# A change to a kernel

A Trainium2 kernel in raw Bass. Each change is traced through the code before it is run; then its result is given, and at the end why.

## The inputs

From the reference program:

~~~python
kernel_name = 'mk_gnn_ffn_d1_gnn_r32_6dbdd2'
~~~

The reference program's inputs, by name, type and shape:

~~~text
x: float32 [625, 512]
src: int32 [20000]
dst: int32 [20000]
edge_attr_8: float32 [20000, 8]
edge_attr_8_n2: float32 [20000, 8]
L0_gnn_Wqkv: float32 [512, 1536]
L0_gnn_bqkv: float32 [1536]
L0_gnn_Wo: float32 [512, 512]
L0_gnn_bo: float32 [512]
L0_gnn_ln1_g: float32 [512]
L0_gnn_ln1_b: float32 [512]
L0_gnn_W1: float32 [512, 2048]
L0_gnn_b1: float32 [2048]
L0_gnn_W2: float32 [2048, 512]
L0_gnn_b2: float32 [512]
L0_gnn_ln2_g: float32 [512]
L0_gnn_ln2_b: float32 [512]
L0_ffn_gate_w: float32 [8, 512]
L0_ffn_biases: float32 [8]
L0_ffn_w1: float32 [8, 512, 1024]
L0_ffn_w3: float32 [8, 512, 1024]
L0_ffn_w2: float32 [8, 1024, 512]
L0_ffn_sw1: float32 [512, 1024]
L0_ffn_sw3: float32 [512, 1024]
L0_ffn_sw2: float32 [1024, 512]
~~~

## The kernel

This version passes the check below. Parts that the changes do not touch are left out, as marked.

~~~python
from contextlib import ExitStack
import concourse.bass as bass
from concourse import mybir
P = 128
F32 = mybir.dt.float32
I32 = mybir.dt.int32
U32 = mybir.dt.uint32
F32R = mybir.dt.float32r
ALU = mybir.AluOpType
ACT = mybir.ActivationFunctionType
AX = mybir.AxisListType
N = 625
D = 512
DC = D // P
H = 8
DH = D // H
NE = 20000
FF = 4 * D
HID = 1024
HC = HID // P
EX = 8
NT = -(-N // P)
# ... lines 23 to 28 stand in the diff
BPT = P // BN
CT = 5
CHUNK = CT * P
EP, EJ = 125, NE // 125
REC = 2 + H
BIG = 1e30
TINY = 2.0 ** -64
STAGES = 6
UW = 256
UM = UW // P
UNITS = HID // UW
SLOT = 4096
CB = 2
CAP = CB * P
# ... lines 43 to 48 stand in the diff
def program(nc, x, src, dst, edge_attr_8, edge_attr_8_n2, Wqkv, bqkv, Wo, bo, ln1_g, ln1_b, W1, b1, W2, b2,
            ln2_g, ln2_b, gate_w, biases, w1, w3, w2, sw1, sw3, sw2, out):
    with ExitStack() as ctx:
        def sb(name, shape, dt=F32):
            return ctx.enter_context(nc.sbuf_tensor(name, shape, dt))
        semaphores = {}
        def sem(name):
            if name not in semaphores:
                semaphores[name] = ctx.enter_context(nc.semaphore(name))
            return semaphores[name]
        w_hi = sb("weights_hi", [P, 4 * SLOT])
        xs = sb("xs", [P, NT, D])
        hT = sb("hT", [P, DC, NP])
        vs = sb("vs", [P, NT, D])
        iota_n = sb("iota_n", [P, NP])
        ident = sb("ident", [P, P])
        ones = sb("ones", [P, P])
        below = sb("below", [P, P])
        small = sb("small", [P, 64])
        gate_sb = sb("gate", [P, 80])
        tab_f = sb("tab_f", [1, 3 * NB + 1])
        tab = sb("tab", [1, 2 * NB + 1], I32)
        most = sb("most", [1, 1], I32)
# ... lines 72 to 79 stand in the diff
        def two_slots(stage, name, n=2 * SLOT):
            return (memory(stage, f"weights_lo_{name}", [P, n]), memory(stage, f"work_{name}", [P, 12 * NP]))
        def all_slots(w_lo):
            return [w[:, i * SLOT:(i + 1) * SLOT] for w, n in ((w_lo, 2), (w_hi, 4)) for i in range(n)]
        with ExitStack() as graph_layer:
            wo = memory(graph_layer, "wo", [P, DC, D])
            with ExitStack() as attention_part:
                big = memory(attention_part, "big", [P, 16, NP])
# ... lines 88 to 94 stand in the diff
            work = memory(graph_layer, "work_ff", [P, 12 * NP])
            feed_forward(nc, sem, x, bo, ln2_g, ln2_b, b1, b2, wo, w_hi, xs, hT, vs, work, small, ident, psum)
        with ExitStack() as stage:
            w_lo, work = memory(stage, "weights_lo_shared", [P, 2 * SLOT]), memory(stage, "gate_work", [P, 1300])
            routing(nc, sem, w_in, gate_w, biases, w1, w3, w2, sw1, sw3, sw2, rows_d, all_slots(w_lo), xs, hT,
                    vs, work, gate_sb, iota_n, below, ones, most, small, ident, psum)
        experts_routed(nc, sem, w_in, w1, w3, w2, rows_d, y_d, out, all_slots(w_hi), xs, hT, vs, gate_sb, most, ident,
                       psum)
        with ExitStack() as stage:
            big = memory(stage, "big_all", [P, 16, NP])
            w_lo, work = two_slots(stage, "all")
            experts_all(nc, sem, w_in, w1, w3, w2, out, all_slots(w_lo), big, xs, hT, work, gate_sb, most, psum)
class Order:
    def __init__(self, eng, sem, base=0):
        self.eng, self.sem, self.base, self.n = eng, sem, base, 0
    def done(self, ins):
        ins.then_inc(self.sem, 1)
        self.n += 1
    def wait(self):
        self.eng.wait_ge(self.sem, self.base + self.n)
    def link(self, ins):
# ... lines 116 to 122 stand in the diff
    blk = free[:, 3 * EJ:4 * EJ]
    near = free[:, 4 * EJ:(4 + H) * EJ]
    path = free[:, (4 + H) * EJ:(4 + 2 * H) * EJ]
    rec = free[:, (4 + 2 * H) * EJ:(4 + 2 * H + REC) * EJ].rearrange("p (j c) -> p j c", c=REC)
    eq = w_hi[0:EP, 0:EJ * NB].rearrange("p (j b) -> p j b", b=NB)
    pos = w_hi[0:EP, EJ * NB:2 * EJ * NB].rearrange("p (j b) -> p j b", b=NB)
    rest_lo = w_lo[:, DC * 3 * D:]
# ... lines 130 to 133 left out
    zeros = rest_lo[:, 4 * EJ:4 * EJ + D]
    ends_t = small[0:2 * NB, 60:61]
    loaded, consts, edge_own, edge_turned, stored, tabled, poolown, eq_used = map(
        sem, ("edge_loaded", "edge_consts", "edge_own", "edge_turned", "edge_stored", "edge_tabled", "edge_poolown",
              "eq_used"))
    wqkv = w_lo[:, 0:DC * 3 * D].rearrange("p (c n) -> p c n", c=DC)
    w1 = w_hi[:, 0:DC * FF].rearrange("p (c n) -> p c n", c=DC)
    w2 = w_hi[:, 2 * SLOT:2 * SLOT + DC * FF].rearrange("p (c n) -> p c n", n=D)
    g1 = work[:, 0:D]
    s1 = work[:, D:2 * D]
    bv = work[:, 2 * D:3 * D]
    hrow = [work[:, (3 + i) * D:(4 + i) * D] for i in range(2)]
    stage = [work[:, (6 + i) * NP:(7 + i) * NP] for i in range(STAGES)]
    eps = small[:, 0:1]
    bqk_row = work[0:2 * DC, 5 * D:5 * D + P]
    bqk = small[:, 1:9]
    std = small[:, 10:15]
    rstd = small[:, 15:20]
# ... lines 152 to 160 stand in the diff
    scale = float(D) ** -0.5
# ... lines 162 to 171 stand in the diff
            sp.dma_start(wqkv, Wqkv.rearrange("(c p) n -> p c n", p=P)).then_inc(wqkv_in, 16)
            sp.dma_start(ints[:, 0, :], src.rearrange("(p j) -> p j", j=EJ)).then_inc(loaded, 16)
            sp.dma_start(ints[:, 1, :], dst.rearrange("(p j) -> p j", j=EJ)).then_inc(loaded, 16)
            sp.dma_start(near, edge_attr_8.rearrange("(p j) h -> p (j h)", j=EJ)).then_inc(loaded, 16)
            sp.dma_start(path, edge_attr_8_n2.rearrange("(p j) h -> p (j h)", j=EJ)).then_inc(loaded, 16)
# ... lines 177 to 183 stand in the diff
                         rec.rearrange("p j c -> p (j c)")).then_inc(stored, 16)
            sp.wait_ge(eq_used, 1)
            sp.dma_start(w1, W1.rearrange("(c p) n -> p c n", p=P)).then_inc(later_in, 16)
            sp.dma_start(w2, W2.rearrange("(c p) n -> p c n", p=P)).then_inc(later_in, 16)
            for i, (h, t) in enumerate(pairs):
                done = s_act if i % 2 == 0 else s_dve
                sp.wait_ge(done, i // 2 + 1)
                sp.dma_start(logits_d[t * BPT:(t + 1) * BPT, h, :, :].rearrange("b l s -> b l s"),
                             stage[i % STAGES]).then_inc(s_out[i % STAGES], 16)
# ... lines 193 to 199 stand in the diff
            pool.memset(xs[:, NT - 1, :], 0.0).then_inc(zeroed, 1)
            pool.memset(ident[:, :], 0.0).then_inc(poolown, 1)
            pool.memset(pad, 0.0).then_inc(poolown, 1)
            pool.memset(below[:, :], 1.0).then_inc(poolown, 1)
            pool.wait_ge(poolown, 3)
            pool.affine_select(out=ident[:, :], in_=ident[:, :], compare_op=ALU.not_equal, fill=1.0, base=0,
                               pattern=[[-1, P]], channel_multiplier=1).then_inc(consts, 1)
            pool.iota(iota_n[:, :], [[1, NP]], base=0, channel_multiplier=0, **exact).then_inc(consts, 1)
            pool.iota(e_up, [[1, EJ]], base=1, channel_multiplier=EJ, **exact).then_inc(consts, 1)
            pool.iota(e_down, [[-1, EJ]], base=NE, channel_multiplier=-EJ, **exact).then_inc(consts, 1)
            pool.memset(ones[:, :], 1.0).then_inc(consts, 1)
            pool.memset(pad.rearrange("p (t c) -> p t c", c=REC)[:, :, 1:2], -1.0).then_inc(consts, 2)
            pool.memset(zeros, 0.0).then_inc(consts, 1)
            pool.affine_select(out=below[:, :], in_=below[:, :], compare_op=ALU.is_gt, fill=0.0, base=0,
                               pattern=[[1, P]], channel_multiplier=-1).then_inc(consts, 1)
        @block.vector
        def _(dve):
# ... lines 217 to 225 stand in the diff
                    o.done(dve.bn_aggr(mv[:, t, :], stats[:, t, :]))
                o.wait()
                dve.wait_ge(stds, norm + 1)
                o.link(dve.reciprocal(rstd, std))
                if norm == 0:
                    for t in range(NT):
                        o.done(dve.tensor_scalar(xs[:, t, :], xs[:, t, :], mv[:, t, 0:1], rstd[:, t:t + 1],
                                                 ALU.subtract, ALU.mult))
                    o.wait()
            dve.wait_ge(vec_in, 64)
            dve.wait_ge(bqk_turned, 1)
            dve.tensor_scalar(bqk[:, 0:DC], psum[7][:, 0:DC], scale, None, ALU.mult).then_inc(bqk_ready, 1)
            dve.tensor_copy(bqk[:, DC:2 * DC], psum[7][:, DC:2 * DC]).then_inc(bqk_ready, 1)
            for t in range(NT):
                r = hrow[t % 2]
                if t >= 2:
                    dve.wait_ge(turned, t - 1)
                o.link(dve.scalar_tensor_tensor(out=r, in0=xs[:, t, :], scalar=mv[:, t, 0:1], in1=g1,
                                                op0=ALU.subtract, op1=ALU.mult))
                dve.scalar_tensor_tensor(out=r, in0=r, scalar=rstd[:, t:t + 1], in1=s1, op0=ALU.mult,
                                         op1=ALU.add).then_inc(rows, 1)
# ... lines 247 to 250 left out
            oe.done(dve.tensor_tensor(rec[:, :, 2:REC], near.rearrange("p (j h) -> p j h", h=H),
                                      path.rearrange("p (j h) -> p j h", h=H), ALU.add))
            oe.link(dve.tensor_scalar(blk_i, ints[:, 1, :], BN.bit_length() - 1, None, ALU.arith_shift_right))
            oe.link(dve.tensor_copy(blk, blk_i))
# ... lines 255 to 262 left out
            for t in range(NT):
                dve.wait_ge(v_ps, t + 1)
                dve.tensor_tensor(vs[:, t, :], psum[4 + t % 2][:, :], bv, ALU.add).then_inc(v_sb, 1)
# ... lines 266 to 273 left out
            dve.tensor_copy(tab[0:1, :], tab_f[0:1, 0:2 * NB + 1]).then_inc(tabled, 1)
            for i in range(1, len(pairs), 2):
                dve.wait_ge(s_ps, i + 1)
# ... lines 277 to 282 left out
        def _(act):
            for norm in range(2):
                act.wait_ge(own, 1 + 10 + 16 * norm)
                act.activation(std, mv[:, :, 1], ACT.Sqrt, bias=eps).then_inc(stds, 1)
            for t in range(NT):
                act.wait_ge(turned, t + 1)
                act.activation(hT[:, :, t * P:(t + 1) * P], psum[t % 2][:, :].rearrange("p (c n) -> p c n", c=DC),
                               ACT.Copy).then_inc(moved, 1)
            act.wait_ge(bqk_ready, 2)
            for m in range(2 * DC):
                for half in range(2):
                    i = 2 * m + half
                    act.wait_ge(qk_ps, i + 1)
                    act.activation(big[:, m, half * HALF:(half + 1) * HALF], psum[i % 4][:, 0:HALF], ACT.Identity,
                                   bias=bqk[:, m:m + 1], scale=scale if m < DC else 1.0).then_inc(qk_sb, 1)
            for i in range(0, len(pairs), 2):
                act.wait_ge(s_ps, i + 1)
# ... lines 300 to 303 left out
                act.activation(stage[i % STAGES][:, HALF:NP], b[:, 0:HALF], ACT.Copy).then_inc(s_act, 1)
        @block.tensor
        def _(pe):
            pe.wait_ge(consts, 9)
            pe.wait_ge(vec_in, 64)
            pe.transpose(psum[7][:, 0:2 * DC], bqk_row, ident[0:2 * DC, 0:2 * DC]).then_inc(bqk_turned, 1)
            for t in range(NT):
                pe.wait_ge(rows, t + 1)
                if t >= 2:
                    pe.wait_ge(moved, t - 1)
# ... lines 314 to 316 left out
                last.then_inc(turned, 1)
            pe.wait_ge(moved, NT)
            pe.wait_ge(wqkv_in, 16)
            for m in range(2 * DC):
                for half in range(2):
                    i = 2 * m + half
                    if i >= 4:
                        pe.wait_ge(qk_sb, i - 3)
# ... lines 325 to 327 left out
                    last.then_inc(qk_ps, 1)
            for t in range(NT):
                if t >= 2:
                    pe.wait_ge(v_sb, t - 1)
# ... lines 332 to 334 left out
                last.then_inc(v_ps, 1)
            pe.wait_ge(edge_own, 10)
            pe.transpose(psum[6][0:2 * NB, 0:EP], ends, ident[0:EP, 0:EP]).then_inc(edge_turned, 1)
# ... lines 338 to 340 left out
            pe.wait_ge(qk_sb, 4 * DC)
            pe.wait_ge(v_sb, NT)
            for i, (h, t) in enumerate(pairs):
# ... lines 344 to 346 left out
                if i >= 4:
                    pe.wait_ge(s_act if i % 2 == 0 else s_dve, i // 2 - 1)
# ... lines 349 to 352 left out
                last.then_inc(s_ps, 1)
def attention(nc, sem, rec_d, logits_d, big, hT, vs, iota_n, ident, ones, tab, small, psum):
    with ExitStack() as stage:
# ... lines 356 to 359 left out
        R = sb("bias_exp", [P, CT, P])
        Rhi, Rlo = ([sb(f"bias_exp_{name}{i}", [P, CT, P], F32R) for i in range(2)] for name in ("hi", "lo"))
        onehot = [sb(f"onehot{i}", [P, CT, NP], F32R) for i in range(2)]
        S = [sb(f"logits{i}", [P, NP]) for i in range(2)]
# ... lines 364 to 370 left out
        attention_blocks(nc, sem, rec_d, logits_d, big, hT, vs, iota_n, ident, ones, tab, small, psum,
                         X, R, Rhi, Rlo, onehot, S, L, PR, XM, rec, miss, minus_big, diag)
def attention_blocks(nc, sem, rec_d, logits_d, big, hT, vs, iota_n, ident, ones, tab, small, psum,
# ... lines 374 to 381 left out
    (consts, poolown, x_ready, xm_ready, xm_turned, own, diag_ready, rep_ready, d_done, r_ready, oh_ready,
     l_ready, g_ready, e_ready, inv_ready, p_ready, p_turned, pt_ready, o_ready, o_moved, w_ready, rhi_ready, rlo_ready, last_oh_ready) = map(sem, (
# ... lines 384 to 391 left out
    with nc.Block() as block:
# ... lines 393 to 427 left out
        def _(pool):
            longest = pool.value_load(tab[0:1, 2 * NB:2 * NB + 1], min_val=-NE, max_val=NE)
            with pool.If(longest < CHUNK + 1):
# ... lines 431 to 433 left out
                def biases(b, k, came):
# ... lines 435 to 441 left out
                    pool.tensor_tensor(m, m, m, ALU.mult).then_inc(poolown, 1)
# ... lines 443 to 447 left out
                    pool.tensor_tensor(X[k % 2].rearrange("p t (h d) -> p t h d", h=H),
                                       rec[k % 2][:, :, 2:REC].unsqueeze(3).broadcast_to([P, CT, H, BN]),
                                       m.unsqueeze(2).broadcast_to([P, CT, H, BN]), ALU.add).then_inc(x_ready, 1)
# ... lines 451 to 475 left out
        def _(dve):
            longest = dve.value_load(tab[0:1, 2 * NB:2 * NB + 1], min_val=-NE, max_val=NE)
            with dve.If(longest < CHUNK + 1):
# ... lines 479 to 489 left out
                def diagonal(b, k):
# ... lines 491 to 493 left out
                    dve.tensor_scalar(diag, ident[:, :], worst, -BIG / 10, ALU.mult, ALU.max).then_inc(diag_ready, 1)
# ... lines 495 to 498 left out
                def weights(b, k):
# ... lines 500 to 502 left out
                    dve.tensor_tensor_reduce(PR[:, 0:HALF], lo[:, 0:HALF], L[:, 0:HALF], 1.0, 1e-37, ALU.mult, ALU.add,
                                             total).then_inc(own, 1)
                    wait_past(dve, own, 2 * b + 1)
                    dve.tensor_tensor_reduce(PR[:, HALF:NP], hi[:, 0:HALF], L[:, HALF:NP], 1.0, total, ALU.mult,
                                             ALU.add, guard).then_inc(own, 1)
                    wait_past(dve, own, 2 * b + 2)
                    dve.reciprocal(inv, guard).then_inc(inv_ready, 1)
                def guards(b, k, came, further, came_on):
# ... lines 511 to 514 left out
                    dve.tensor_tensor_reduce(L, L, S[k % 2], -1.0, 3e38, ALU.add, ALU.min, nguard).then_inc(g_ready, 1)
# ... lines 516 to 552 left out
        def _(act):
            longest = act.value_load(tab[0:1, 2 * NB:2 * NB + 1], min_val=-NE, max_val=NE)
            with act.If(longest < CHUNK + 1):
# ... lines 556 to 573 left out
                def norm(b):
# ... lines 575 to 605 left out
        def _(pe):
            longest = pe.value_load(tab[0:1, 2 * NB:2 * NB + 1], min_val=-NE, max_val=NE)
            with pe.If(longest < CHUNK + 1):
                def turn_largest(b, k):
                    wait_past(pe, xm_ready, b + 1)
                    wait_past(pe, d_done, b)
                    pe.transpose(psT, XM[:, k % 2, :], ident[:, :]).then_inc(xm_turned, 1)
                def spread(b):
                    wait_past(pe, diag_ready, b + 1)
                    pe.matmul(psM, ones[:, :], diag, start=True, stop=True).then_inc(rep_ready, 1)
# ... lines 616 to 668 left out
def feed_forward(nc, sem, x, bo, ln2_g, ln2_b, b1, b2, wo, w_hi, xs, hT, vs, work, small, ident, psum):
    with ExitStack() as stage:
# ... lines 671 to 679 left out
        feed_forward_units(nc, sem, x, bo, ln2_g, ln2_b, b1, b2, wo, w_hi, xs, hT, vs, work, small, ident, psum,
                           rows_T, w1s, w2s, hid, h32)
def feed_forward_units(nc, sem, x, bo, ln2_g, ln2_b, b1, b2, wo, w_hi, xs, hT, vs, work, small, ident, psum,
                       rows_T, w1s, w2s, hid, h32):
    w1 = w_hi[:, 0:DC * FF].rearrange("p (c n) -> p c n", c=DC)
    w2 = w_hi[:, 2 * SLOT:2 * SLOT + DC * FF].rearrange("p (c n) -> p c n", n=D)
    g2, s2, bo_r, b2_r = (work[:, i * D:(i + 1) * D] for i in range(4))
    xin = work[:, 5 * D:10 * D].rearrange("p (t n) -> p t n", t=NT)
    hrow = [work[:, (10 + i) * D:(11 + i) * D] for i in range(2)]
    b1_row = work[0:FF // P, 12 * D:12 * D + P]
    b1c = vs[:, 0, 0:FF // P]
    eps = small[:, 0:1]
    std = small[:, 10:15]
    rstd = small[:, 15:20]
    mv = small[:, 20:30].rearrange("p (t c) -> p t c", c=2)
    stats = small[:, 30:60].rearrange("p (t c) -> p t c", c=6)
# ... lines 696 to 698 left out
    (vec_in, x_in, zeroed, own, stds, rows, turned, moved, rows_lo, o_ps, b1_turned, b1_ready, split_hi, split_lo, u_ps,
     u_sb, h_hi, h_lo, y_ps, y_sb, eps_set) = map(sem, (
# ... lines 701 to 703 left out
    with nc.Block() as block:
        @block.sync
        def _(sp):
            for to, vec in ((g2, ln2_g), (s2, ln2_b), (bo_r, bo), (b2_r, b2)):
                sp.dma_start(to, vec.rearrange("(a n) -> a n", a=1).broadcast_to([P, D])).then_inc(vec_in, 16)
            sp.dma_start(b1_row, b1.rearrange("(m p) -> m p", p=P)).then_inc(vec_in, 16)
# ... lines 710 to 716 stand in the diff
        @block.vector
        def _(dve):
            def weights_lo(m):
                dve.wait_ge(split_hi, 2 * m + 1)
                dve.tensor_tensor(w1s[m % 2][1], w1[:, :, m * P:(m + 1) * P], w1s[m % 2][0], ALU.subtract)\
                   .then_inc(split_lo, 1)
                dve.wait_ge(split_hi, 2 * m + 2)
                dve.tensor_tensor(w2s[m % 4][1], w2[:, m, :], w2s[m % 4][0], ALU.subtract).then_inc(split_lo, 1)
            o = Order(dve, own)
            dve.memset(eps, EPS).then_inc(eps_set, 1)
            weights_lo(0)
            def low_rows(t):
                dve.wait_ge(moved, t + 1)
# ... lines 730 to 732 left out
            def row(t):
                r = hrow[t % 2]
                dve.wait_ge(stds, t + 1)
                o.link(dve.reciprocal(rstd[:, t:t + 1], std[:, t:t + 1]))
                if t >= 2:
                    dve.wait_ge(turned, t - 1)
                o.link(dve.scalar_tensor_tensor(out=r, in0=xs[:, t, :], scalar=mv[:, t, 0:1], in1=g2,
                                                op0=ALU.subtract, op1=ALU.mult))
                dve.scalar_tensor_tensor(out=r, in0=r, scalar=rstd[:, t:t + 1], in1=s2, op0=ALU.mult,
                                         op1=ALU.add).then_inc(rows, 1)
            dve.wait_ge(vec_in, 80)
            for t in range(NT):
                o.done(dve.tensor_tensor(xs[:, t, :], xs[:, t, :], bo_r, ALU.add))
            o.wait()
            for t in range(NT):
                dve.wait_ge(o_ps, t + 1)
                dve.tensor_tensor(xs[:, t, :], xs[:, t, :], psum[t % 2][:, :], ALU.add).then_inc(h1_ready, 1)
                dve.wait_ge(h1_ready, t + 1)
                o.link(dve.bn_stats(stats[:, t, :], xs[:, t, :]))
# ... lines 752 to 760 left out
            dve.tensor_copy(b1c, psum[7][:, 0:MC]).then_inc(b1_ready, 1)
            for m in range(MC):
                if m + 1 < MC:
                    weights_lo(m + 1)
                dve.wait_ge(h_hi, m + 1)
# ... lines 766 to 772 stand in the diff
                dve.wait_ge(y_ps, t + 1)
                dve.tensor_tensor(xs[:, t, :], xs[:, t, :], psum[t][:, :], ALU.add).then_inc(y_sb, 1)
        @block.scalar
        def _(act):
            def weights_hi(m):
# ... lines 778 to 783 left out
            for t in range(NT + 1):
                if t < NT:
                    act.wait_ge(mv_ready, t + 1)
                    act.activation(std[:, t:t + 1], mv[:, t, 1:2], ACT.Sqrt, bias=eps).then_inc(stds, 1)
                if t:
                    act.wait_ge(turned, t)
                    act.activation(rows_T[0][:, :, (t - 1) * P:t * P],
                                   psum[2 + (t - 1) % 2][:, :].rearrange("p (c n) -> p c n", c=DC), ACT.Copy)\
                       .then_inc(moved, 1)
# ... lines 793 to 806 left out
        def _(pe):
            passes = ((0, 0), (0, 1), (1, 0))
            def turn(t):
                pe.wait_ge(rows, t + 1)
# ... lines 811 to 815 left out
                last.then_inc(turned, 1)
# ... lines 817 to 825 left out
            pe.wait_ge(vec_in, 80)
            pe.transpose(psum[7][:, 0:MC], b1_row, ident[0:MC, 0:MC]).then_inc(b1_turned, 1)
# ... lines 828 to 855 left out
def routing(nc, sem, w_in, gate_w, biases, w1, w3, w2, sw1, sw3, sw2, rows_d, slots, xs, hT, vs, work, gate_sb, iota_n,
            below, ones, most, small, ident, psum):
    with ExitStack() as stage:
# ... lines 859 to 868 left out
        routing_units(nc, sem, w_in, gate_w, biases, w1, w3, w2, sw1, sw3, sw2, rows_d, slots, xs, hT, vs, work,
                      gate_sb, iota_n, below, ones, most, small, ident, psum, rows_T, w1s, w3s, w2s, hid, h32, gated)
def routing_units(nc, sem, w_in, gate_w, biases, w1, w3, w2, sw1, sw3, sw2, rows_d, slots, xs, hT, vs, work, gate_sb,
                  iota_n, below, ones, most, small, ident, psum, rows_T, w1s, w3s, w2s, hid, h32, gated):
    gate_row = work[0:EX, 0:D]
    bias_r = work[:, D:D + EX]
    gate_t = work[:, D + 8:D + 8 + DC * EX].rearrange("p (c e) -> p c e", c=DC)
    names = gate_views(gate_sb)
    gates, prob, slot_i = names["gates"], names["prob"], names["slot_i"]
    sc, sbias, top, topb, pick0, pick1, cum, tot, base, picked = (
        work[:, D + 40 + 40 * i:D + 80 + 40 * i].rearrange("p (t e) -> p t e", t=NT) for i in range(10))
    idx = work[:, D + 600:D + 640].bitcast(U32).rearrange("p (t e) -> p t e", t=NT)
    idx_f = work[:, D + 640:D + 680].rearrange("p (t e) -> p t e", t=NT)
    psums = work[:, D + 680:D + 685]
    first_slot = work[:, D + 688:D + 696]
# ... lines 884 to 889 stand in the diff
    rstd = small[:, 15:20]
    mv = small[:, 20:30].rearrange("p (t c) -> p t c", c=2)
    stats = small[:, 30:60].rearrange("p (t c) -> p t c", c=6)
    (vec_in, own, stds, rows, turned, moved, gate_turned, sc_ps, best, exp_out, a_ps, a_sb, b_sb, y_ps, y_sb,
     picks_ready, cum_ps, slots_ready, scattered) = map(sem, (
         "ro_vec_in", "ro_own", "ro_stds", "ro_rows", "ro_turned", "ro_moved", "gate_turned", "sc_ps", "best",
# ... lines 896 to 902 stand in the diff
    def unit(n, a, m):
        return a[:, m, :] if n == 2 else a[:, :, m * P:(m + 1) * P]
    def split(n, m):
        return w2s[m % 4] if n == 2 else (w1s, w3s)[n][m % 2]
    up_bank = psum[NT:8]
    gate_ps, score_ps = psum[7][:, HALF:HALF + DC * EX], psum[NT - 1][:, 0:NT * EX]
    cum_bank, tot_bank = (psum[7][:, HALF + i * NT * EX:HALF + (i + 1) * NT * EX] for i in range(2))
    with nc.Block() as block:
        @block.sync
        def _(sp):
            sp.dma_start(gate_row, gate_w).then_inc(vec_in, 16)
            sp.dma_start(bias_r, biases.rearrange("(a n) -> a n", a=1).broadcast_to([P, EX])).then_inc(vec_in, 16)
            for u in range(UNITS):
                for n, (to, frm) in enumerate(shared):
                    cut = (slice(None), slice(u * UM, (u + 1) * UM)) if n == 2 else \
                        (slice(None), slice(None), slice(u * UW, (u + 1) * UW))
                    sp.dma_start(to[cut], frm[cut]).then_inc(shared_in[u], 16)
            for to, frm in expert_parts(slots, 3, w1[0], w3[0], w2[0]):
# ... lines 921 to 935 stand in the diff
            o = Order(dve, own)
            for t in range(NT):
                o.done(dve.bn_stats(stats[:, t, :], xs[:, t, :]))
            o.wait()
            for t in range(NT):
                o.done(dve.bn_aggr(mv[:, t, :], stats[:, t, :]))
            dve.wait_ge(stds, 1)
            o.link(dve.reciprocal(rstd, std))
            for t in range(NT):
                dve.tensor_scalar(vs[:, t, :], xs[:, t, :], mv[:, t, 0:1], rstd[:, t:t + 1], ALU.subtract,
                                  ALU.mult).then_inc(rows, 1)
            dve.wait_ge(gate_turned, 1)
            o.link(dve.tensor_copy(gate_t, gate_ps.rearrange("p (c e) -> p c e", c=DC)))
            for t in range(NT):
                dve.wait_ge(rows_hi, t + 1)
                cut = slice(t * P, (t + 1) * P)
                dve.tensor_tensor(rows_T[1][:, :, cut], hT[:, :, cut], rows_T[0][:, :, cut], ALU.subtract)\
# ... lines 953 to 957 left out
            def hidden(m, half):
# ... lines 959 to 963 left out
                dve.tensor_tensor(h32[m % 2][:, half * HALF:(half + 1) * HALF], gated[i % 2],
                                  up_bank[(2 * i + 1) % 3][:, 0:HALF], ALU.mult).then_inc(b_sb, 1)
# ... lines 966 to 989 left out
            for k, pick in enumerate((pick0, pick1)):
                o.done(dve.tensor_tensor(pick, iota_n[:, 0:EX].unsqueeze(1).broadcast_to([P, NT, EX]),
                                         idx_f[:, :, k:k + 1].broadcast_to([P, NT, EX]), ALU.is_equal))
            o.wait()
            dve.tensor_tensor(picked, pick0, pick1, ALU.add).then_inc(picks_ready, 1)
# ... lines 995 to 997 left out
            o.link(dve.tensor_scalar(prob, prob, 1.0, None, ALU.add))
            o.link(dve.reciprocal(prob, prob))
            o.link(dve.tensor_reduce(psums, prob, AX.X, ALU.add))
            o.link(dve.reciprocal(psums, psums))
            o.link(dve.tensor_tensor(prob, prob, psums.unsqueeze(2).broadcast_to([P, NT, 2]), ALU.mult))
            dve.wait_ge(cum_ps, 1)
            o.done(dve.memset(base[:, 0, :], 0.0))
            o.done(dve.tensor_scalar(first_slot, iota_n[:, 0:EX], float(CAP), None, ALU.mult))
# ... lines 1006 to 1008 left out
            dve.sem_inc(counts_taken, 1)
            chunk(3)
            for t in range(1, NT):
                o.link(dve.tensor_tensor(base[:, t, :], base[:, t - 1, :], tot[:, t - 1, :], ALU.add))
            chunk(4)
            o.link(dve.tensor_tensor(count, base[:, NT - 1, :], tot[:, NT - 1, :], ALU.add))
            o.link(dve.tensor_reduce(most_f, count, AX.X, ALU.max))
            o.done(dve.tensor_copy(most[0:1, 0:1], most_f[0:1, :]))
            o.link(dve.tensor_tensor(cum, cum, base, ALU.add))
            o.link(dve.tensor_tensor(cum, cum, first_slot.unsqueeze(1).broadcast_to([P, NT, EX]), ALU.add))
# ... lines 1019 to 1024 stand in the diff
            o.link(dve.tensor_tensor(gates, pick1, prob[:, :, 1:2].broadcast_to([P, NT, EX]), ALU.mult))
            o.done(dve.tensor_tensor(gates, gates, weighed, ALU.add))
            chunk(6)
            chunk(7)
            for t in range(NT):
                dve.wait_ge(y_ps, t + 1)
                dve.tensor_tensor(xs[:, t, :], xs[:, t, :], psum[t][:, :], ALU.add).then_inc(y_sb, 1)
        @block.scalar
        def _(act):
            act.wait_ge(own, 2 * NT)
            act.activation(std, mv[:, :, 1], ACT.Sqrt, bias=eps).then_inc(stds, 1)
            for t in range(NT):
                cut = slice(t * P, (t + 1) * P)
                act.wait_ge(turned, t + 1)
                act.activation(hT[:, :, cut], psum[2 + t % 2][:, :].rearrange("p (c n) -> p c n", c=DC),
                               ACT.Copy).then_inc(moved, 1)
                act.wait_ge(moved, t + 1)
                act.activation(rows_T[0][:, :, cut], hT[:, :, cut], ACT.Copy).then_inc(rows_hi, 1)
# ... lines 1043 to 1066 left out
        def _(pe):
            pe.wait_ge(vec_in, 32)
# ... lines 1069 to 1072 left out
            for t in range(NT):
                pe.wait_ge(rows, t + 1)
                if t >= 2:
                    pe.wait_ge(moved, t - 1)
# ... lines 1077 to 1079 left out
                last.then_inc(turned, 1)
            passes = ((0, 0), (0, 1), (1, 0))
            pe.wait_ge(rows_lo, NT)
            def up(m):
                for half in range(2):
                    for n in range(2):
                        k = 4 * m + 2 * half + n
                        if k == 14:
                            pe.wait_ge(counts_taken, 1)
# ... lines 1089 to 1107 left out
            pe.wait_ge(own, 2 * NT + 2)
# ... lines 1109 to 1114 left out
            for m in range(1, HC):
                up(m)
                if m == 1:
                    pe.wait_ge(own, 2 * NT + 3)
# ... lines 1119 to 1129 left out
def gate_views(gate_sb):
    return dict(gates=gate_sb[:, 0:NT * EX].rearrange("p (t e) -> p t e", t=NT),
                prob=gate_sb[:, 40:50].rearrange("p (t k) -> p t k", t=NT),
                slot_i=gate_sb[:, 60:70].bitcast(I32).rearrange("p (k t) -> p k t", k=2))
# ... lines 1134 to 1139 left out
def experts_routed(nc, sem, w_in, w1, w3, w2, rows_d, y_d, out, slots, xs, hT, vs, gate_sb, most, ident, psum):
    with ExitStack() as stage:
# ... lines 1142 to 1153 left out
        routed_units(nc, sem, w_in, w1, w3, w2, rows_d, y_d, out, slots, xs, hT, vs, gate_sb, most, ident, psum,
                     w1s, w3s, w2s, xT, hid, h32, gated, y_st)
def routed_units(nc, sem, w_in, w1, w3, w2, rows_d, y_d, out, slots, xs, hT, vs, gate_sb, most, ident, psum,
                 w1s, w3s, w2s, xT, hid, h32, gated, y_st):
    names = gate_views(gate_sb)
    prob, slot_i = names["prob"], names["slot_i"]
    got = (hT.rearrange("p c n -> p (c n)").rearrange("p (t n) -> p t n", t=NT), vs)
# ... lines 1161 to 1164 left out
    (x_turned, x_hi, x_lo, w_hi_ready, w_lo_ready, a_ps, a_sb, b_sb, h_hi, h_lo, y_ps, y_sb, sums,
     stored) = map(sem, (
         "xe_turned", "xe_hi", "xe_lo", "w_hi_ready", "w_lo_ready", "re_a_ps", "re_a_sb", "re_b_sb",
         "h_hi", "h_lo", "re_y_ps", "re_y_sb", "re_sums", "re_stored"))
    x_in = [sem(f"xe_in{i}") for i in range(2)]
# ... lines 1170 to 1178 left out
    with nc.Block() as block:
        @block.sync
        def _(sp):
            fullest = sp.value_load(most[0:1, 0:1], min_val=0, max_val=NP)
            with sp.If(fullest < CAP + 1):
                def number(v):
                    return v if isinstance(v, int) else sp.snap(v)
                def x_rows(first, k):
                    sp.dma_start(xrow[k], rows_d[bass.ds(first, CAP), :].rearrange("(b p) n -> p b n", p=P))\
                      .then_inc(x_in[k], 16)
                def store(first, blk):
                    sp.dma_start(y_d[bass.ds(first, P), :], y_st[blk]).then_inc(y_out[blk], 16)
                def expert(e, k, last):
                    next_e, x_first = number(e + 1), number((e + 2) * CAP)
                    split = [number((e * UNITS + u) * 3 + 3) for u in range(UNITS)]
                    y_first = [number((e - 1) * CAP + blk * P) for blk in range(CB)]
# ... lines 1195 to 1215 left out
                x_rows(CAP, 1)
                pair(0)
                with sp.Fori(1, PAIRS - 1) as j:
                    pair(j)
                pair(PAIRS - 1, True)
                for blk in range(CB):
# ... lines 1222 to 1231 stand in the diff
            with pool.If(fullest < CAP + 1):
# ... lines 1233 to 1243 stand in the diff
            fullest = dve.value_load(most[0:1, 0:1], min_val=0, max_val=NP)
            with dve.If(fullest < CAP + 1):
                def weights_lo(v, u, n):
                    to = ((w1s, w3s)[n][u % 2] if n < 2 else w2s[u])
                    wait_past(dve, w_hi_ready, v * 3 + (n + 1))
# ... lines 1249 to 1256 left out
                def hidden(v, u, m):
# ... lines 1258 to 1260 left out
                    dve.tensor_tensor(h32[u % 2][:, m, :], gated[m], psum[2 * m + 1][:, 0:CAP], ALU.mult)\
# ... lines 1262 to 1293 left out
                for t in range(NT):
                    n = P if t < NT - 1 else LAST
                    dve.wait_ge(got_in[t], 32)
                    for k in range(2):
                        if k:
                            dve.wait_ge(sums, 2 * t + 1)
                        dve.scalar_tensor_tensor(out=xs[0:n, t, :], in0=got[k][0:n, t, :],
                                                 scalar=prob[0:n, t, k:k + 1], in1=xs[0:n, t, :], op0=ALU.mult,
                                                 op1=ALU.add).then_inc(sums, 1)
        @block.scalar
        def _(act):
            fullest = act.value_load(most[0:1, 0:1], min_val=0, max_val=NP)
            with act.If(fullest < CAP + 1):
# ... lines 1307 to 1318 left out
                def gate(v, m):
                    wait_past(act, a_ps, v * UM + (m + 1))
                    wait_past(act, b_sb, v * UM + (m + 1 - UM))
                    act.activation(gated[m], psum[2 * m][:, 0:CAP], ACT.Silu).then_inc(a_sb, 1)
# ... lines 1323 to 1345 left out
        def _(pe):
            fullest = pe.value_load(most[0:1, 0:1], min_val=0, max_val=NP)
            with pe.If(fullest < CAP + 1):
                passes = ((0, 0), (0, 1), (1, 0))
                def turn(e, k, j):
                    wait_past(pe, x_in[k], j * 16 + 16)
# ... lines 1352 to 1402 left out
def experts_all(nc, sem, w_in, w1, w3, w2, out, slots, big, xs, hT, work, gate_sb, most, psum):
    gates = gate_views(gate_sb)["gates"]
    gated = [work[:, 6 * D + i * HALF:6 * D + (i + 1) * HALF] for i in range(2)]
    (a_ps, a_sb, b_sb, y_ps, y_sb, stored) = map(sem, (
        "re_a_ps", "re_a_sb", "re_b_sb", "re_y_ps", "re_y_sb", "re_stored"))
    with nc.Block() as block:
        @block.sync
        def _(sp):
            fullest = sp.value_load(most[0:1, 0:1], min_val=0, max_val=NP)
            with sp.If(fullest > CAP):
# ... lines 1413 to 1423 left out
                full, rest = node_tiles(out)
                sp.wait_ge(y_sb, NT * EX)
                sp.dma_start(full, xs[:, 0:NT - 1, :]).then_inc(stored, 16)
                sp.dma_start(rest, xs[0:LAST, NT - 1, :]).then_inc(stored, 16)
                sp.wait_ge(stored, 32)
        @block.vector
        def _(dve):
            fullest = dve.value_load(most[0:1, 0:1], min_val=0, max_val=NP)
            with dve.If(fullest > CAP):
                def expert(e, k):
                    for m in range(HC):
                        for half in range(2):
# ... lines 1436 to 1438 left out
                            dve.tensor_tensor(big[:, HC * k + m, half * HALF:(half + 1) * HALF], gated[i % 2],
                                              psum[2 * (i % 2) + 1][:, 0:HALF], ALU.mult).then_inc(b_sb, 1)
                    for t in range(NT):
                        wait_past(dve, y_ps, e * NT + (t + 1))
                        wait_past(dve, y_sb, e * NT + (t + 1 - NT))
                        dve.scalar_tensor_tensor(out=xs[:, t, :], in0=psum[4 + t % 2][:, :],
                                                 scalar=gates[:, t, bass.ds(e, 1)], in1=xs[:, t, :],
                                                 op0=ALU.mult, op1=ALU.add).then_inc(y_sb, 1)
# ... lines 1447 to 1494 left out
def attention_any(nc, sem, rec_d, logits_d, big, hT, vs, iota_n, ident, ones, tab, small, psum):
    with ExitStack() as stage:
# ... lines 1497 to 1499 left out
        attention_chunks(nc, sem, rec_d, logits_d, big, hT, vs, iota_n, ident, ones, tab, small, psum,
# ... lines 1501 to 1504 left out
def attention_chunks(nc, sem, rec_d, logits_d, big, hT, vs, iota_n, ident, ones, tab, small, psum,
# ... lines 1506 to 1522 left out
    with nc.Block() as block:
# ... lines 1524 to 1542 left out
        def _(pool):
            longest = pool.value_load(tab[0:1, 2 * NB:2 * NB + 1], min_val=-NE, max_val=NE)
            with pool.If(longest > CHUNK):
                pool.memset(minus_big, -BIG).then_inc(consts, 1)
                pool.memset(zeros, 0.0).then_inc(consts, 1)
                pool.memset(tiny, TINY).then_inc(consts, 1)
                pool.wait_ge(consts, 3)
                with pool.Fori(0, NB) as b:
                    for sweep in range(2):
                        with pool.Fori(0, NCH) as c:
# ... lines 1553 to 1558 left out
                            pool.tensor_tensor(miss, miss, miss, ALU.mult).then_inc(poolown, 1)
                            pool.wait_ge(poolown, v * 3 + 2)
                            pool.tensor_tensor(miss, miss, minus_big.unsqueeze(1).broadcast_to([P, CT, BN]),
                                               ALU.mult).then_inc(poolown, 1)
# ... lines 1563 to 1568 left out
        def _(dve):
            longest = dve.value_load(tab[0:1, 2 * NB:2 * NB + 1], min_val=-NE, max_val=NE)
            with dve.If(longest > CHUNK):
# ... lines 1572 to 1574 left out
                with dve.Fori(0, NB) as b:
                    dve.wait_ge(xm_turned, b + 1)
                    dve.memset(XM[:, 0, :], -BIG).then_inc(own, 1)
                    with dve.Fori(0, NCH) as c:
# ... lines 1579 to 1581 left out
                        dve.wait_ge(own, u + 1)
                        dve.tensor_reduce(XM[:, 1, :], X.rearrange("p t m -> p m t"), AX.X, ALU.max).then_inc(own, 1)
                        dve.wait_ge(own, u + 2)
                        dve.tensor_tensor(XM[:, 0, :], XM[:, 0, :], XM[:, 1, :], ALU.max).then_inc(own, 1)
                        dve.wait_ge(own, u + 3)
# ... lines 1587 to 1591 left out
                    dve.tensor_scalar(diag, ident[:, :], worst, -BIG / 10, ALU.mult, ALU.max).then_inc(diag_ready, 1)
# ... lines 1593 to 1606 left out
                    dve.tensor_tensor(L, L, S, ALU.add).then_inc(own, 1)
                    dve.wait_ge(own, b * (2 * NCH + 4) + (2 * NCH + 2))
# ... lines 1609 to 1611 left out
                    dve.tensor_tensor_reduce(PR[:, 0:HALF], lo[:, 0:HALF], L[:, 0:HALF], 1.0, 0.0, ALU.mult, ALU.add,
                                             total).then_inc(own, 1)
                    dve.wait_ge(own, b * (2 * NCH + 4) + (2 * NCH + 3))
                    dve.tensor_tensor_reduce(PR[:, HALF:NP], hi[:, 0:HALF], L[:, HALF:NP], 1.0, total, ALU.mult,
                                             ALU.add, guard).then_inc(own, 1)
                    dve.wait_ge(own, b * (2 * NCH + 4) + (2 * NCH + 4))
# ... lines 1618 to 1655 left out
        def _(pe):
            longest = pe.value_load(tab[0:1, 2 * NB:2 * NB + 1], min_val=-NE, max_val=NE)
            with pe.If(longest > CHUNK):
# ... lines 1659 to 1661 left out
                with pe.Fori(0, NT) as j:
                    with pe.Fori(0, BPT) as k:
                        b = j * BPT + k
                        pe.wait_ge(xm_ready, b + 1)
                        pe.transpose(psT, XM[:, 0, :], ident[:, :]).then_inc(xm_turned, 1)
                        pe.wait_ge(diag_ready, b + 1)
                        pe.matmul(psM, ones[:, :], diag, start=True, stop=True).then_inc(rep_ready, 1)
# ... lines 1669 to 1716 left out
~~~

## The check

Each version is built for the chip and then run in the instruction-level simulator with its race detector on. The run must end, and the outputs must be finite and agree with the reference within bounds. A version can fail by a data race, a semaphore race, a deadlock, NaN or inf, wrong values, a read of memory that it has not written, or a refusal by the build. The simulator fills memory that was never written with NaN and refuses most reads of bytes that still belong to an earlier tile.

## Change 1, to the kernel above

~~~diff
--- before.py
+++ after.py
@@ -23,6 +23,9 @@
 NP = NT * P
 HALF = NP // 2
 LAST = N - (NT - 1) * P
+EVEN = LAST // 16 * 16
+LAST_CUTS = ((0, EVEN), (EVEN, LAST))
+SPARE = P - LAST + 1
 EPS = 1e-5
 BN = P // H
 NB = NP // BN
@@ -43,6 +46,8 @@
 def node_tiles(ap):
     full = ap[0:(NT - 1) * P, :].rearrange("(t p) n -> p t n", p=P)
     return full, ap[(NT - 1) * P:N, :]
+def row_cuts(t):
+    return ((0, P),) if t < NT - 1 else LAST_CUTS
 def wait_past(eng, sem, value):
     if not isinstance(value, int) or value > 0:
         eng.wait_ge(sem, value)
@@ -72,8 +77,8 @@
         psum = [ctx.enter_context(nc.psum_tensor(f"ps{i}", [P, 512], F32)) for i in range(8)]
         logits_d = nc.dram_tensor("logits_scratch", [NB, H, BN, NP], F32, kind="Internal").ap()
         rec_d = nc.dram_tensor("record_scratch", [NE + CHUNK, REC], F32, kind="Internal").ap()
-        rows_d = nc.dram_tensor("slot_rows", [EX * CAP, D], F32, kind="Internal").ap()
-        y_d = nc.dram_tensor("slot_results", [EX * CAP, D], F32, kind="Internal").ap()
+        rows_d = nc.dram_tensor("slot_rows", [EX * CAP + SPARE, D], F32, kind="Internal").ap()
+        y_d = nc.dram_tensor("slot_results", [EX * CAP + SPARE, D], F32, kind="Internal").ap()
         w_in = [sem(f"w_in{i}") for i in range(2)]
         def memory(stage, name, shape):
             return stage.enter_context(nc.sbuf_tensor(name, shape, F32))
@@ -88,7 +93,7 @@
                 with ExitStack() as stage:
                     w_lo, work = two_slots(stage, "before", DC * 3 * D + 4 * EJ + D)
                     projections(nc, sem, src, dst, edge_attr_8, edge_attr_8_n2, x, Wqkv, bqkv, Wo, W1, W2, ln1_g, ln1_b,
-                                rec_d, rows_d, logits_d, wo, w_lo, w_hi, big, xs, hT, vs, work, small, tab_f, tab,
+                                rec_d, rows_d, y_d, logits_d, wo, w_lo, w_hi, big, xs, hT, vs, work, small, tab_f, tab,
                                 iota_n, ident, ones, below, psum)
                 attention(nc, sem, rec_d, logits_d, big, hT, vs, iota_n, ident, ones, tab, small, psum)
                 attention_any(nc, sem, rec_d, logits_d, big, hT, vs, iota_n, ident, ones, tab, small, psum)
@@ -116,7 +121,7 @@
         self.done(ins)
         self.wait()
 def projections(nc, sem, src, dst, edge_attr_8, edge_attr_8_n2, x, Wqkv, bqkv, Wo, W1, W2, ln1_g, ln1_b, rec_d,
-                rows_d, logits_d, wo, w_lo, w_hi, big, xs, hT, vs, work, small, tab_f, tab, iota_n, ident, ones, below, psum):
+                rows_d, y_d, logits_d, wo, w_lo, w_hi, big, xs, hT, vs, work, small, tab_f, tab, iota_n, ident, ones, below, psum):
     free = big.rearrange("p a n -> p (a n)")[0:EP, 8 * NP:16 * NP]
     ints = free[:, 0:2 * EJ].bitcast(I32).rearrange("p (a j) -> p a j", a=2)
     blk_i = free[:, 2 * EJ:3 * EJ].bitcast(I32)
@@ -152,9 +157,10 @@
     mv = small[:, 20:30].rearrange("p (t c) -> p t c", c=2)
     stats = small[:, 30:60].rearrange("p (t c) -> p t c", c=6)
     pairs = [(h, t) for t in range(NT) for h in range(H)]
-    (x_in, vec_in, wqkv_in, later_in, zeroed, own, stds, rows, turned, moved, qk_ps, qk_sb, v_ps, v_sb, s_ps, s_act,
+    x_in = [sem(f"x_in{t}") for t in range(NT)]
+    (vec_in, wqkv_in, later_in, zeroed, own, stds, rows, turned, moved, qk_ps, qk_sb, v_ps, v_sb, s_ps, s_act,
      s_dve, bqk_ready) = map(sem, (
-        "x_in", "vec_in", "wqkv_in", "later_in", "tail_zeroed", "ln_own", "ln_stds", "h_rows", "h_turned", "h_moved",
+        "vec_in", "wqkv_in", "later_in", "tail_zeroed", "ln_own", "ln_stds", "h_rows", "h_turned", "h_moved",
         "qk_ps", "qk_sb", "v_ps", "v_sb", "s_ps", "s_act", "s_dve", "bqk_ready"))
     s_out = [sem(f"s_out{i}") for i in range(STAGES)]
     bqk_turned = sem("bqk_turned")
@@ -162,10 +168,12 @@
     with nc.Block() as block:
         @block.sync
         def _(sp):
-            full, rest = node_tiles(x)
+            for t in range(NT - 1):
+                sp.dma_start(xs[:, t, :], x[t * P:(t + 1) * P, :]).then_inc(x_in[t], 16)
             sp.wait_ge(zeroed, 1)
-            sp.dma_start(xs[:, 0:NT - 1, :], full).then_inc(x_in, 16)
-            sp.dma_start(xs[0:LAST, NT - 1, :], rest).then_inc(x_in, 16)
+            for r0, r1 in LAST_CUTS:
+                sp.dma_start(xs[r0:r1, NT - 1, :], x[(NT - 1) * P + r0:(NT - 1) * P + r1, :])\
+                  .then_inc(x_in[NT - 1], 16)
             sp.dma_start(bqk_row, bqkv[0:2 * D].rearrange("(m p) -> m p", p=P)).then_inc(vec_in, 16)
             for to, vec in ((g1, ln1_g), (s1, ln1_b), (bv, bqkv[2 * D:3 * D])):
                 sp.dma_start(to, vec.rearrange("(a n) -> a n", a=1).broadcast_to([P, D])).then_inc(vec_in, 16)
@@ -177,7 +185,8 @@
             sp.dma_start(wo[:, :, :], Wo.rearrange("(c p) n -> p c n", p=P)).then_inc(later_in, 16)
             sp.wait_ge(consts, 9)
             sp.dma_start(rec_d[NE:NE + CHUNK, :].rearrange("(p t) c -> p (t c)", t=CT), pad).then_inc(stored, 16)
-            sp.dma_start(rows_d.rearrange("(a p) n -> p a n", p=P),
+            sp.dma_start(y_d[EX * CAP:EX * CAP + SPARE, :], zeros[0:SPARE, :]).then_inc(stored, 16)
+            sp.dma_start(rows_d[0:EX * CAP, :].rearrange("(a p) n -> p a n", p=P),
                          zeros.unsqueeze(1).broadcast_to([P, EX * CB, D])).then_inc(stored, 16)
             sp.wait_ge(edge_own, 3)
             sp.dma_start(rec_d[0:NE, :].rearrange("(p j) c -> p (j c)", j=EJ),
@@ -193,7 +202,7 @@
             for k in range(STAGES):
                 sp.wait_ge(s_out[k], 16 * len(pairs[k::STAGES]))
             sp.wait_ge(later_in, 48)
-            sp.wait_ge(stored, 48)
+            sp.wait_ge(stored, 64)
         @block.gpsimd
         def _(pool):
             exact = dict(allow_small_or_imprecise_dtypes=True)
@@ -217,9 +226,10 @@
             o = Order(dve, own)
             dve.memset(eps, EPS).then_inc(own, 1)
             o.n += 1
-            dve.wait_ge(x_in, 32)
             for norm in range(2):
                 for t in range(NT):
+                    if norm == 0:
+                        dve.wait_ge(x_in[t], 16 * len(row_cuts(t)))
                     o.done(dve.bn_stats(stats[:, t, :], xs[:, t, :]))
                 o.wait()
                 for t in range(NT):
@@ -710,7 +720,8 @@
             full, rest = node_tiles(x)
             sp.wait_ge(zeroed, 1)
             sp.dma_start(xin[:, 0:NT - 1, :], full).then_inc(x_in, 16)
-            sp.dma_start(xin[0:LAST, NT - 1, :], rest).then_inc(x_in, 16)
+            for r0, r1 in LAST_CUTS:
+                sp.dma_start(xin[r0:r1, NT - 1, :], rest[r0:r1, :]).then_inc(x_in, 16)
         @block.gpsimd
         def _(pool):
             pool.memset(xin[:, NT - 1, :], 0.0).then_inc(zeroed, 1)
@@ -766,7 +777,7 @@
                 dve.tensor_tensor(hid[m % 2][1], h32[m % 2], hid[m % 2][0], ALU.subtract).then_inc(h_lo, 1)
                 if 2 <= m < 2 + NT:
                     t = m - 2
-                    dve.wait_ge(x_in, 32)
+                    dve.wait_ge(x_in, 48)
                     o.link(dve.tensor_tensor(xin[:, t, :], xin[:, t, :], b2_r, ALU.add))
                     o.link(dve.tensor_tensor(xs[:, t, :], xs[:, t, :], xin[:, t, :], ALU.add))
             for t in range(NT):
@@ -884,6 +895,7 @@
     slot_f = work[:, D + 700:D + 710].rearrange("p (k t) -> p k t", k=2)
     count = work[:, D + 712:D + 720]
     most_f = work[:, D + 720:D + 721]
+    own_row, spare_slot = work[:, D + 722:D + 723], work[:, D + 723:D + 724]
     weighed = work[:, D + 740:D + 780].rearrange("p (t e) -> p t e", t=NT)
     eps = small[:, 0:1]
     std = small[:, 10:15]
@@ -896,7 +908,7 @@
          "ro_exp_out", "sh_a_ps", "sh_a_sb", "sh_b_sb", "sh_y_ps", "sh_y_sb", "picks_ready", "cum_ps",
          "slots_ready", "scattered"))
     shared_in = [sem(f"shared_in{i}") for i in range(UNITS)]
-    counts_taken = sem("counts_taken")
+    counts_taken, spares_own, spares_made = map(sem, ("counts_taken", "spares_own", "spares_made"))
     rows_hi, rows_lo, split_hi, split_lo, h_hi, h_lo = map(sem, ("sh_rows_hi", "sh_rows_lo", "sh_split_hi",
                                                                  "sh_split_lo", "sh_h_hi", "sh_h_lo"))
     shared = expert_parts(slots, 0, sw1, sw3, sw2)
@@ -921,15 +933,22 @@
                 sp.dma_start(to, frm).then_inc(w_in[0], 16)
         @block.gpsimd
         def _(pool):
+            pool.iota(spare_slot, [[1, 1]], base=EX * CAP - LAST, channel_multiplier=1,
+                      allow_small_or_imprecise_dtypes=True).then_inc(spares_own, 1)
+            pool.memset(own_row, 1.0).then_inc(spares_own, 1)
+            pool.wait_ge(spares_own, 2)
+            pool.affine_select(out=own_row, in_=own_row, compare_op=ALU.is_ge, fill=0.0, base=LAST - 1,
+                               pattern=[[0, 1]], channel_multiplier=-1).then_inc(spares_made, 1)
+            pool.affine_select(out=spare_slot, in_=spare_slot, compare_op=ALU.is_ge, fill=0.0, base=-LAST,
+                               pattern=[[0, 1]], channel_multiplier=1).then_inc(spares_made, 1)
             pool.wait_ge(slots_ready, 1)
             fullest = pool.value_load(most[0:1, 0:1], min_val=0, max_val=NP)
             with pool.If(fullest < CAP + 1):
                 for t in range(NT):
-                    n = P if t < NT - 1 else LAST
                     for k in range(2):
                         pool.indirect_dma_start(
-                            out=rows_d, out_offset=bass.IndirectOffsetOnAxis(ap=slot_i[0:n, k, t:t + 1], axis=0),
-                            in_=vs[0:n, t, :], in_offset=None).then_inc(scattered, 16)
+                            out=rows_d, out_offset=bass.IndirectOffsetOnAxis(ap=slot_i[:, k, t:t + 1], axis=0),
+                            in_=vs[:, t, :], in_offset=None).then_inc(scattered, 16)
                 pool.wait_ge(scattered, 16 * 2 * NT)
         @block.vector
         def _(dve):
@@ -1019,6 +1038,9 @@
             for k, pick in enumerate((pick0, pick1)):
                 o.link(dve.tensor_tensor(weighed, pick, cum, ALU.mult))
                 o.link(dve.tensor_reduce(slot_f[:, k, :], weighed, AX.X, ALU.add))
+            dve.wait_ge(spares_made, 2)
+            last_tile = slot_f[:, :, NT - 1]
+            o.link(dve.tensor_scalar(last_tile, last_tile, own_row, spare_slot, ALU.mult, ALU.add))
             dve.tensor_copy(slot_i, slot_f).then_inc(slots_ready, 1)
             chunk(5)
             o.link(dve.tensor_tensor(weighed, pick0, prob[:, :, 0:1].broadcast_to([P, NT, EX]), ALU.mult))
@@ -1222,10 +1244,10 @@
                     sp.wait_ge(y_sb, (EX - 1) * CB + (blk + 1))
                     store((EX - 1) * CAP + blk * P, blk)
                 for t in range(NT):
-                    n = P if t < NT - 1 else LAST
                     sp.wait_ge(sums, 2 * t + 2)
-                    sp.dma_start(out[t * P:t * P + n, :], xs[0:n, t, :]).then_inc(stored, 16)
-                sp.wait_ge(stored, 16 * NT)
+                    for r0, r1 in row_cuts(t):
+                        sp.dma_start(out[t * P + r0:t * P + r1, :], xs[r0:r1, t, :]).then_inc(stored, 16)
+                sp.wait_ge(stored, 16 * (NT - 1 + len(LAST_CUTS)))
         @block.gpsimd
         def _(pool):
             fullest = pool.value_load(most[0:1, 0:1], min_val=0, max_val=NP)
@@ -1233,11 +1255,10 @@
                 for blk in range(CB):
                     pool.wait_ge(y_out[blk], 16 * EX)
                 for t in range(NT):
-                    n = P if t < NT - 1 else LAST
                     for k in range(2):
                         pool.indirect_dma_start(
-                            out=got[k][0:n, t, :], out_offset=None, in_=y_d,
-                            in_offset=bass.IndirectOffsetOnAxis(ap=slot_i[0:n, k, t:t + 1], axis=0))\
+                            out=got[k][:, t, :], out_offset=None, in_=y_d,
+                            in_offset=bass.IndirectOffsetOnAxis(ap=slot_i[:, k, t:t + 1], axis=0))\
                             .then_inc(got_in[t], 16)
         @block.vector
         def _(dve):
~~~

### Trace

1. The hunks in order.
 - Constants: N=625, NT=5, LAST=113, so EVEN=112, LAST_CUTS=((0,112),(112,113)), SPARE=16.
 - `row_cuts(t)`: one cut for t<4, two for t=4.
 - `rows_d`, `y_d` grow from 2048 to 2064 rows.
 - `projections` takes `y_d`.
 - `x_in` becomes five semaphores.
 - The x load is per tile, the last tile in two cuts.
 - 16 zero rows go to `y_d`; the `rows_d` fill is limited to 0:2048; `stored` waits 64.
 - The vector engine waits per tile on `x_in[t]`.
 - `feed_forward`: `rest` in two cuts, `x_in` waits 48.
 - `routing`: `own_row`, `spare_slot`, semaphores `spares_own`, `spares_made`, two `affine_select`s, a full-tile scatter, a `tensor_scalar` on `slot_f`.
 - `experts_routed`: output in cuts, full-tile gather.

2. x load. Tiles 0 to 3 write `xs[:, t, :]` with no wait on `zeroed`. Does the memset touch them? `pool.memset(xs[:, NT - 1, :], 0.0)` covers tile 4 only. Tile 4's two cuts follow `sp.wait_ge(zeroed, 1)` and write rows 0..111 and 112, disjoint. `x_in[4]` collects 16+16=32 and the wait is 16*2=32; `x_in[0]` collects 16 and waits 16. Each wait asks for the full sum, so no partial DMA count can satisfy it. The pad rows 113..127 come from the memset, ordered through zeroed, sp, the DMA and `x_in[4]`. Norm 1 rereads after norm 0 on the same engine. Closed.

3. Zero rows. `zeros[0:SPARE, :]` is [16, 512], matching `y_d[2048:2064, :]`. `zeros` comes from a memset counted in `consts`; the increments add to 1+1+1+1+1+2+1+1=9, and `sp.wait_ge(consts, 9)` stands before. `stored` receives pad, `y_d`, `rows_d` and `rec_d`: 4*16=64, equal to the new wait. `rows_d[0:2048]` with p=128 gives a=16=EX*CB. No reader can meet these writes before the closing wait.

4. `feed_forward`. `x_in` there gets 16 for tiles 0..3, then 16+16: 48, as waited. `xin` rows 0..111 and 112 are disjoint, after `zeroed`. This name is a local of that function; its semaphore's string is left out. The removed "x_in" string in `projections` cannot lower a count that this stage needs, since the passing version waited 32 here from two DMAs of its own.

5. New routing columns. `gate_work` has 1300 columns; D+722=1234 and D+723=1235. Neighbours: `most_f` ends at 1233, `weighed` begins at 1252, `count` is 1224..1231. No overlap. Pool writes both columns before anything reads them: iota and memset, then `pool.wait_ge(spares_own, 2)`, then the selects, which is the wait the Trainium skill asks for before reading another Pool instruction's result where cores may differ.

6. Values. `own_row`: 112-p >= 0 keeps 1.0 for p=0..112, 0 for 113..127. `spare_slot`: iota 1935+p; p-113 >= 0 keeps 2048 at p=113 and 2062 at p=127, 0 below. The largest index, 2062, lies inside 2064 rows. Distinct within one DMA.

7. `slot_f` update. `last_tile` is `slot_f[:, :, 4]`, [128, 2]. Each earlier reduce is an `o.link`, so its writes have landed. `dve.wait_ge(spares_made, 2)` needs both selects. Two fp32 [P,1] pointer scalars share a dtype, as the Trainium skill on VectorE requires. The update is linked before `tensor_copy(slot_i, slot_f)`. For p=40: slot*1+0; for p=120: slot*0+2055, given a finite old slot; pad rows come from zeroed inputs, and the passing version also ran whole-tile arithmetic on them.

8. Does the extra increment on `own` upset another wait? The printed waits are 2*NT, 2*NT+2 and 2*NT+3, all reached before the counts are computed; the new increment comes later and `Order.n` counts it. Could Pool block? Its spare work needs nothing from the vector engine, so `spares_made` always reaches 2 and no cycle arises.

9. Scatter. `vs[:, t, :]` is written on all 128 partitions by the vector engine's `tensor_scalar`, so pad rows hold data. Is any destination shared? Real rows keep their slots. For t=4, k=0 and k=1 both send vs row p to 2048+(p-113): two DMAs write rows 2048..2062, with no wait between; the only wait is `scattered, 160` at the end. The Trainium skill says two DMAs through one engine or queue are not ordered in completion. This is an unordered write pair in the literal sense. Both carry the same bytes (`vs[:, 4, :]`), and `x_rows` reads, per expert 0..7, rows below 2048, so no value depends on which lands last. Whether the detector resolves indirect destinations row by row is not shown: the earlier ten scatters also target `rows_d` without mutual waits, so it does not treat each as writing the whole tensor. It must resolve exact rows to object here.

10. Gather. `got[k][:, t, :]` covers pad partitions; indices 2048..2062 read `y_d` rows zeroed in `projections`, a finished block. Expert stores reach at most 7*256+128+128=2048 rows, so none touches the spares. Two gathers from the same rows are reads only, into hT and vs separately. `got_in[t]` collects 32, as waited; the sums still use 0:n.

11. Output. `row_cuts(4)` sends 512..623 and 624. `stored` counts 4*16+2*16=96 and waits 16*(4+2)=96. `experts_all` uses the same semaphore under the opposite condition with its own 32. No leftover `n` is used in the edited loops.

12. Weighing. Counts, bounds, first writes and operands close. The riskiest access is the pair of scatters to rows 2048..2062; values are closed by identical bytes and by no reader above 2048, while ordering is left open, so a data race is the rival forecast. A detector that follows indirect destinations by row would report it; one that does not, or that keeps a queue's DMAs in order, would not. A pass is expected, with real doubt.

Verdict before the run: it passes the check (chance of passing: 62 in 100).

### Result

The version failed with a data race.

~~~text
RaceCondition: Single-core race (core 0)
WRITE(slot_rows) without proper synchronization with prior op WRITE(slot_rows) that updates scattered to 144, but this WRITE only waited on scattered >= 0. Both are SDMA packets (numbered per (queue, engine) ring, over the whole run, in the order their producers registered them): prior is packet #8 on SWDGE queue 0 (qPoolDynamic) engine 12; current is packet #9 on SWDGE queue 0 (qPoolDynamic) engine 12: same ring (engine 12), but no packet from #8 up to (not including) #9 carries DMB or WB, and a bit on the later packet itself orders nothing before it. Remedy: DMB or WB on the earlier packet ( [cut]
Prior Instruction I-6098 :  PL DMACopy out=[dt.float32@slot_rows_set:[[512, 2064], [1, 512]]] in=[dt.float32@vs_set+2048:[[2560, 128], [1, 512]], dt.int32@gate_set+64:[[80, 128], [1, 1]], R[Pool_last_index_6096]] queue=qPoolDynamic mode=Copy oob_is_err=True cce_op=AluOpType.bypass single_packet=False ant_dge_precooked=False  update:S[scattered]+=16
Current Instruction I-6101 :  PL DMACopy out=[dt.float32@slot_rows_set:[[512, 2064], [1, 512]]] in=[dt.float32@vs_set+2048:[[2560, 128], [1, 512]], dt.int32@gate_set+69:[[80, 128], [1, 1]], R[Pool_last_index_6099]] queue=qPoolDynamic mode=Copy oob_is_err=True cce_op=AluOpType.bypass single_packet=False ant_dge_precooked=False  update:S[scattered]+=16
~~~

## Trying a fix

Step 9 found it: instructions I-6098 and I-6101 are the k=0 and k=1 scatters of t=4, reading `slot_i` at offsets 64 and 69 and sharing spare rows 2048 to 2062. The second waits for 0, while the first brings `scattered` to 144. The message's remedy is cut.

~~~diff
--- before.py
+++ after.py
@@ -947,4 +947,6 @@
                 for t in range(NT):
                     for k in range(2):
+                        if t == NT - 1 and k == 1:
+                            pool.wait_ge(scattered, 16 * (2 * NT - 1))
                         pool.indirect_dma_start(
                             out=rows_d, out_offset=bass.IndirectOffsetOnAxis(ap=slot_i[:, k, t:t + 1], axis=0),
~~~

The last scatter is now issued only at `scattered` 144, which is the full sum of the nine before it, so both writes of the spare rows are ordered. The final wait for 160 keeps its sum, and no earlier scatter depends on the tenth, so no deadlock follows. The two gathers only read the shared rows of `y_d`. The remaining risk is a fault in `experts_routed` that the stopped run had not reached. Chance of passing: 88 in 100.

The patched version passed the check.

The run confirms that holding the tenth scatter until the nine before it have landed cures the race; the patched version was not run on a chip. It gives up the overlap of that scatter with the other eight too, whose rows it does not share. The phrase "`slot_i` at offsets 64 and 69" above is wrong: those are columns of `gate_sb`, and `slot_i` starts at column 60.

## Why change 1 failed

The printed check fails a version by a data race; here that is two writes to the same rows that nothing orders, and their equal bytes did not excuse them. The Trainium skill's page on DMA says that sharing an engine and queue does not order a later DMA's write after an earlier DMA's write. Before the change `slot_i[0:n, ...]` with n = 113 left the pad rows out.

A chip would likely not be harmed: both scatters copy the same 2048-byte rows of `vs`, so either order leaves the same bytes (not run).

The trace in hindsight. Step 9 reached the exact pair, "two DMAs write rows 2048..2062, with no wait between", then weighed it by "Both carry the same bytes". The printed check names a data race and makes no exception for equal bytes. Step 9 also argued that the detector does not treat each earlier scatter as writing the whole tensor. That left a detector that follows rows, which reports this overlap, or one that does not follow indirect destinations; step 12 named both and still forecast a pass.

Step 12 further allowed for a checker that "keeps a queue's DMAs in order", against the skill page step 9 had cited. Step 6's "Distinct within one DMA" was true, but index sets had to be compared across k as well. `spare_slot` is a single column applied to both columns of `last_tile`, which shows the collision.

The pass of the patched version, which adds one wait and changes nothing else, bears out the counts in steps 2 to 4, 10 and 11, apart from the 32 of `experts_all`, whose condition is the opposite of the one under which the scatters ran.

To carry over. When padding rows of several scatters are sent to spare destinations, compare the index sets across all scatters in flight, as well as within each one. Equal data does not excuse an unordered overlap under this check.
